# A change to a kernel

A Trainium2 kernel in raw Bass. Each change is traced through the code before it is run; then its result is given, and at the end why.

## The inputs

The reference program's inputs, by name, type and shape:

~~~text
x: float32 [64, 32, 512]
ctx_768: float32 [64, 257, 384]
L0_xattn_Wq: float32 [512, 1024]
L0_xattn_Wk: float32 [384, 1024]
L0_xattn_Wv: float32 [384, 1024]
L0_xattn_Wo: float32 [1024, 512]
L0_xattn_bo: float32 [512]
L0_attn_Wq: float32 [512, 1024]
L0_attn_Wk: float32 [512, 1024]
L0_attn_Wv: float32 [512, 1024]
L0_attn_Wo: float32 [1024, 512]
L0_attn_rel_bias_emb: float32 [32, 16]
L0_ffn_clip_x: float32 [1]
L0_ffn_clip_down: float32 [1]
L0_ffn_w_gate: float32 [1408, 512]
L0_ffn_w_up: float32 [1408, 512]
L0_ffn_w_down: float32 [512, 1408]
~~~

## The kernel

This version passes the check below. Parts that the changes do not touch are left out, as marked.

~~~python
from contextlib import ExitStack
import concourse.bass as bass
import numpy as np
from concourse import mybir
ALU = mybir.AluOpType
ACT = mybir.ActivationFunctionType
F32 = mybir.dt.float32
F32R = mybir.dt.float32r
BF16 = mybir.dt.bfloat16
I32 = mybir.dt.int32
AX_X = mybir.AxisListType.X
P = 128
EPS = 1e-5
RSQRT_SEED = 0x5F3759DF
ROUND = 1.5 * 2.0 ** 23
BUCKETS = 32
class Places:
    def __init__(self, nc, at):
        self.nc, self.at, self.end, self.where = nc, at, nc.sbuf_usable_end, {}
    def __call__(self, name, shape, dtype):
        size = int(np.prod(shape[1:])) * mybir.dt.size(dtype)
        self.where[name] = self.at
        t = self.nc.alloc_sbuf_tensor_at(name, shape, dtype, offset=self.at)
        self.at += -(-size // 32) * 32
        assert self.at <= self.end, (name, self.at, self.end)
        return t
# ... lines 27 to 68 left out
def bucket_one_hot(queries, keys, copies, together):
    hot = np.zeros((together, BUCKETS, keys // together, copies * queries), np.float32)
    half, exact = BUCKETS // 2, BUCKETS // 4
    for q in range(queries):
        for k in range(keys):
            far = abs(k - q)
            n = far
            if far >= exact:
                n = exact
                while n < half - 1 and far * far >= exact * exact << (n + 1 - exact):
# ... lines 79 to 84 stand in the diff
    chunk = 0
    for s in range(4):
        for j in range(8):
            if j:
                u.append((("Q", s, j), ("q0", "q1")[j % 2]))
# ... lines 90 to 97 stand in the diff
        u += [(("V2", s, 0, 1), "q1"), (("V2", s, 1, 0), "q0"), (("V2", s, 1, 1), "q1")]
        for i in range(4):
# ... lines 100 to 111 left out
            if i == 1:
                u.append((("V2", s, 3, 1), "q1"))
    return u
# ... lines 115 to 124 stand in the diff
def numbered(units):
    seen, out = {}, {}
    for unit, bank in units:
# ... lines 128 to 130 left out
def build_kernel(nc, x, ctx_768, Wq, Wk, Wv, Wo, bo, a_Wq, a_Wk, a_Wv, a_Wo, rel_emb, clip_x, clip_down,
                 w_gate, w_up, w_down, out):
    NB, SQ, D = x.shape
    SK, DC = ctx_768.shape[1:]
    INNER = Wq.shape[1]
    HEADS, DH = 16, 64
    assert INNER == HEADS * DH and SQ == 32 and SK == 2 * P + 1
    TOK = NB * SQ
    TILES = TOK // P
    KD, KC, KI = D // P, DC // P, INNER // P
    SKP = SK + 1
    QSCALE = 1.0 / 8.0
    HID = w_gate.shape[0]
    FC = HID // P
    NCH = TOK // 512
# ... lines 146 to 151 left out
    with ctx:
        def sem(name):
            return ctx.enter_context(nc.semaphore(name))
        BANKS = ["s0", "s1", "t0", "t1", "o0", "o1", "q0", "q1"]
# ... lines 156 to 160 left out
        sb = Places(nc, base)
        ident = sb("ident", [P, P], F32)
        zero = sb("zero", [P, 1], F32)
        ident16 = sb("ident16", [P, P], BF16)
# ... lines 165 to 175 left out
        GROUP = 4
        GROUPS = TILES // GROUP
# ... lines 178 to 205 left out
        sb = Places(nc, STAGED)
# ... lines 207 to 217 left out
        sb.at = max(sb.at, early.at)
# ... lines 219 to 229 left out
        sb = Places(nc, PHASES)
# ... lines 231 to 243 left out
        q2 = [sb(f"q2_{i}", [P, GROUP, P], F32) for i in range(2)]
        k2 = [sb(f"k2_{i}", [P, GROUP, P], F32) for i in range(2)]
# ... lines 246 to 255 stand in the diff
        xnT2 = sb("xnT2", [P, 2, KD, GROUP, P], F32R)
        mx2 = sb("mx2", [P, GROUP, HEADS], F32)
        sum2 = sb("sum2", [P, HEADS], F32)
        wrow = sb("wrow", [P, 8], F32)
# ... lines 260 to 292 stand in the diff
        s_wk = sem("wk_loaded")
# ... lines 294 to 299 left out
        s_out = sem("out_stored")
# ... lines 301 to 318 left out
        s_wclamp = sem("gate_up_clamped")
# ... lines 320 to 327 stand in the diff
        s_hscaled = sem("hidden_scaled")
        s_xscaled = sem("x_scaled")
        s_hround = sem("hidden_rounded")
        s_seen = sem("bank_seen")
        s_clip = sem("clips_loaded")
        s_step3 = sem("vector_step_ffn")
# ... lines 334 to 336 left out
        s_wide = sem("down_scales_wide")
# ... lines 338 to 356 left out
        s_ln2 = sem("output_norm_step")
        s_wgu = sem("gate_up_chunk_stored")
        s_wguback = sem("gate_up_back")
# ... lines 360 to 369 left out
        class Stage:
            def __init__(self, start, sections):
                self.sections, self.end = {}, dict(start)
                for name, units, t0, turns in sections:
                    places, per = numbered(units)[0], total((units, 1))
                    at = {b: self.end[b] - per[b] * t0 for b in BANKS}
                    self.sections[name] = (places, per, at)
                    self.end = {b: self.end[b] + per[b] * turns for b in BANKS}
            def __call__(self, unit, t=0, section="first"):
                places, _, _ = self.sections[section]
                b, n = places[unit]
                return b, self.before(b, t, section, n)
            def before(self, b, t, section, n=0):
                _, per, at = self.sections[section]
                return per[b] * t + (at[b] + n)
        PLAN1 = [("project", project_units(), 0, 1), ("first", cross_units("first"), 0, 1),
                 ("loop", cross_units("loop"), 1, TILES - 2), ("last", cross_units("last"), TILES - 1, 1),
                 ("tail", tail_units(), TILES, 1)]
# ... lines 388 to 399 stand in the diff
        def flat(ap):
            return ap.rearrange("p k n -> p (k n)")
        def empty(pe, place):
            b, n = place
            pe.wait_ge(drained[b], n + 1)
            return bank[b], filled[b]
        def full(eng, place):
            b, n = place
            eng.wait_ge(filled[b], n + 1)
            return bank[b], drained[b]
        def taken(eng, place):
            b, n = place
            eng.wait_ge(drained[b], n + 2)
# ... lines 413 to 680 left out
        def act_cross_tile(act, t, section):
# ... lines 682 to 693 left out
            for b in range(4):
# ... lines 695 to 717 left out
                    ctxT(b, 1)
# ... lines 719 to 724 stand in the diff
                if after:
# ... lines 726 to 733 stand in the diff
                act_probsT(act, t, 0, k, section)
# ... lines 735 to 746 left out
        class Chain:
            def __init__(self, dve, done, counter=s_dve):
                self.dve, self.done, self.n, self.counter = dve, done, 0, counter
            def step(self, ins):
                ins.then_inc(self.counter, 1)
                self.n += 1
            def link(self, ins):
                self.step(ins)
                self.dve.wait_ge(self.counter, self.done + self.n)
# ... lines 756 to 762 left out
        def rsqrt_of(ch, stats, ln, tiles):
            V = nc.vector
            def stat(i):
                return stats[:, tiles, i:i + 1].rearrange("p t a -> p (t a)")
            mean, spread, var, half, r, y = (ln[:, i, tiles] for i in range(6))
            ch.step(V.tensor_tensor(mean, stat(1), stat(4), ALU.add))
            ch.step(V.tensor_tensor(spread, stat(1), stat(4), ALU.subtract))
            ch.link(V.tensor_tensor(var, stat(2), stat(5), ALU.add))
            ch.step(V.tensor_scalar(mean, mean, 0.5, None, ALU.mult))
            ch.link(V.scalar_tensor_tensor(spread, spread, 0.25, spread, ALU.mult, ALU.mult))
            ch.link(V.scalar_tensor_tensor(var, var, 1.0 / D, spread, ALU.mult, ALU.add))
            ch.link(V.tensor_scalar(var, var, EPS, None, ALU.add))
            ch.step(V.tensor_scalar(half, var, 0.5, None, ALU.mult))
            ch.link(V.tensor_scalar(r.bitcast(I32), var.bitcast(I32), -0.5, float(RSQRT_SEED), ALU.mult, ALU.add))
            for _ in range(3):
                ch.link(V.tensor_tensor(y, r, r, ALU.mult))
                ch.link(V.scalar_tensor_tensor(y, y, -1.0, half, ALU.mult, ALU.mult))
                ch.link(V.scalar_tensor_tensor(r, y, 1.5, r, ALU.add, ALU.mult))
# ... lines 781 to 810 left out
        def dve_qk_low(dve, t, rg, section=None):
# ... lines 812 to 878 left out
        def dve_cross_tile(dve, t, section):
# ... lines 880 to 893 left out
            for b in range(4):
# ... lines 895 to 928 left out
                    dve_attended(dve, t, b, 1, section)
# ... lines 930 to 935 stand in the diff
                    ctxT(b, 2)
# ... lines 937 to 940 left out
                if not more and b == 1:
                    dve_group_stats(dve, GROUPS, x_in2)
# ... lines 943 to 950 stand in the diff
                dve_probsT(dve, t, 0, k, section)
# ... lines 952 to 958 left out
        def pool_split(pool, t, b, section):
# ... lines 960 to 966 left out
            else:
                pool.wait_ge(filled["o1"], U1.before("o1", t, section))
            pool.wait_ge(s_ctx[i], 32 * t + 16 * (b // 2 + 1))
            G = nc.gpsimd
            G.tensor_tensor(flat(c_nat[i][:, 0, :, :]), flat(c_raw[i][:]), zero[:].to_broadcast([P, 2 * DC]),
                            ALU.add).then_inc(s_chi, 1)
# ... lines 973 to 1058 left out
        def rows(ap, t, ahead=0):
            later = ap[ahead * P:, :]
            return later[t * P:(t + 1) * P, :] if isinstance(t, int) else later[bass.ds(t * P, P), :]
# ... lines 1062 to 1064 left out
        def own(unit):
            return U2(unit, 0, "self")
# ... lines 1067 to 1126 left out
        def pe_self_out(pe, s, i):
# ... lines 1128 to 1131 left out
            for k in range(KI):
                if k % 4 == 0:
                    taken(pe, own(("A2", s, i, k // 4)))
                for part, moving in PARTS:
                    m = pe.matmul(ps[:], aT2[:, part, k, :], w[moving][:, k, :],
                                  start=(k, part, moving) == (0, 0, 0), stop=(k, part) == (KI - 1, 1))
# ... lines 1138 to 1151 stand in the diff
            pe.wait_ge(s_emb, 16 * (KPB + 1))
            ps, done = empty(pe, own(("BIAS",)))
# ... lines 1154 to 1181 left out
        def act_copy(act, place, out):
            ps, free = full(act, place)
            nc.scalar.activation(out, ps[:], ACT.Copy).then_inc(free, 1)
# ... lines 1185 to 1193 left out
        def act_self_attended(act, s, i):
            for n in range(2):
                act_high(act, own(("A2", s, i, n)), flat(aT2[:, 0, 4 * n:4 * n + 4, :]), cols(512))
        def act_exp(act, s, i):
# ... lines 1198 to 1207 stand in the diff
        def act_weight(act, name):
            act.wait_ge(s_w2[name], 16)
            for raw_, high in zip(halves(w2_raw[name]), halves(w2_high[name])):
                nc.scalar.activation(high, raw_, ACT.Copy).then_inc(s_whigh, 1)
        def act_self_all(act):
            ps, free = full(act, own(("BIAS",)))
            nc.scalar.activation(bias[:].rearrange("p h k -> p k h"), ps[:].rearrange("p (k h) -> p k h", h=HEADS),
                                 ACT.Copy).then_inc(free, 1)
            for s in range(GROUPS):
                for j in range(8):
                    if j:
                        act_self_q(act, s, j)
                    act_self_k(act, s, j)
                    if s == 0 and j == 4:
# ... lines 1222 to 1236 stand in the diff
                act_self_v(act, s, 2, 1)
                act_exp(act, s, 3)
# ... lines 1239 to 1253 left out
        def dve_self_scores(dve, s, j):
            if (s, j) == (0, 0):
                taken(dve, own(("BIAS",)))
            for par in range(2):
                head = 2 * j + par
                ps, free = full(dve, own(("SC", s, j, par)))
                nc.vector.tensor_tensor(pr2[:, :, head, :], ps[:, 0:GROUP * SQ].rearrange("p (t k) -> p t k", k=SQ),
                                        bias[:, head:head + 1, :].to_broadcast([P, GROUP, SQ]), ALU.add).then_inc(free, 1)
# ... lines 1262 to 1286 left out
        def dve_self_attended(dve, s, i):
            for n in range(2):
                own_low(dve, ("A2", s, i, n), flat(aT2[:, 1, 4 * n:4 * n + 4, :]), flat(aT2[:, 0, 4 * n:4 * n + 4, :]), cols(512))
        def dve_self_out(dve, s, i, ch2):
            V = nc.vector
            t = GROUP * s + i
            ps, free = full(dve, own(("WO2", s, i)))
            dve.wait_ge(s_xres, 16 * t + 16 * (TILES + 1))
            if t == 0:
                dve.wait_ge(s_out, 16 * (TILES + 1))
            if s and i == 0:
                dve.wait_ge(s_x3st, 16 * s)
# ... lines 1299 to 1309 stand in the diff
                if not last:
                    dve.wait_ge(s_out, 16 * t + 16 * (TILES + 2))
                V.tensor_scalar(dst, x_out4[:, i, :], out_ln[:, 0, i:i + 1], out_ln[:, 4, i:i + 1], ALU.subtract,
                                ALU.mult).then_inc(s_x3, 1)
            for i in range(tiles.start, tiles.stop):
                t = GROUP * s + i
                dst = xn3_all[:, t, :] if last else x_out4[:, i, :]
                dve.wait_ge(s_x3, t + 1)
                ch2.step(V.tensor_reduce(xmax[:, t:t + 1], dst, AX_X, ALU.max, apply_absolute_value=True))
        def clamp(data, inverse, out, link):
            V = nc.vector
            link(V.tensor_scalar(data, data, inverse, 127.0, ALU.mult, ALU.min))
            return V.tensor_scalar(out, data, -128.0, ROUND, ALU.max, ALU.add)
        def clamp_rounded(data):
# ... lines 1324 to 1329 stand in the diff
            ch.step(V.tensor_scalar(gu_wscale[:, :, c:c + 1], wrow[:, 2:4].rearrange("p (w a) -> p w a", a=1), 1.0,
                                    None, ALU.mult))
            ch.link(V.reciprocal(wrow[:, 4:6], wrow[:, 2:4]))
            for w in range(2):
                clamp(w_stage[:, w, :], wrow[:, 4 + w:5 + w], w_stage[:, w, :], ch.link).then_inc(s_wclamp, 1)
# ... lines 1335 to 1344 stand in the diff
                dve.wait_ge(s_whigh, 2 * "qkvo".index(name) + h + 1)
                nc.vector.tensor_tensor(low, raw_, high.bitcast(F32), ALU.subtract).then_inc(s_wlow, 1)
        def dve_self_all(dve):
            ch, ch2 = Chain(dve, 0, s_dve), Chain(dve, 0, s_ln2)
            for s in range(GROUPS):
                more = s < GROUPS - 1
                for j in range(8):
# ... lines 1352 to 1359 stand in the diff
                    if j == 4 and s == 0:
                        dve_weight(dve, "v")
                    if j == 5 and more:
# ... lines 1363 to 1372 stand in the diff
                dve_self_max(dve, s, 0, ch)
# ... lines 1374 to 1376 left out
                dve.wait_ge(s_wgu, 16 * sum(CHUNKS[:s + 1]))
# ... lines 1378 to 1380 left out
                dve_self_out(dve, s, 0, ch2)
# ... lines 1382 to 1409 stand in the diff
            for s in range(GROUPS):
                more = s < GROUPS - 1
                if more:
                    for i in range(GROUP):
                        full(sp, own(("XT", s, i)))
                    sp.wait_ge(s_out, 16 * (GROUP * (s + 2) + 1))
                    load_x1_group(sp, s + 1)
                sp.dma_start(x_res2[:], rows(x1_dram, GROUP * s)).then_inc(s_xres, 16)
                if s:
                    sp.wait_ge(s_x3, GROUP * s)
                    sp.wait_ge(s_ln2, (GROUP + 18 + GROUP) * s)
                    sp.dma_start(xn3_dram[s - 1], x_out4[:].rearrange("p t d -> p (t d)")).then_inc(s_x3st, 16)
                first = sum(CHUNKS[:s])
# ... lines 1423 to 1429 stand in the diff
                    taken(sp, own(("WO2", s, i)))
                    sp.dma_start(rows(x1_dram, t), x_out4[:, i, :]).then_inc(s_out, 16)
# ... lines 1432 to 1444 stand in the diff
        def pe_x(pe, half, n, section, turn):
# ... lines 1446 to 1452 left out
        def pe_gate_up(pe, n, section):
            for b in ("q0", "q1"):
                pe.wait_ge(drained[b], U3.before(b, n, section, 1))
            for i in range(FC):
                for w in range(2):
                    ps, done = empty(pe, U3(("GU"[w], i), n, section))
                    for k in range(KD):
                        m = pe.matmul(ps[:], wguT[:, i, w, k, :], xqT[:, k, bass.ds(n * 512, 512)],
                                      start=k == 0, stop=k == KD - 1)
# ... lines 1462 to 1494 stand in the diff
                if n < 2:
# ... lines 1496 to 1503 left out
        def act_x_scale(act, half, turn):
            later = xn3_all[:, 2 * half:, :]
            act.wait_ge(s_xround, 2 * turn + (half - 1))
            act.sem_inc(s_seen, 1)
            nc.scalar.activation(x_stage[:, tokens(half), :], later[:, bass.ds(4 * turn, 2), :], ACT.Copy,
                                 scale=tiny[:, 7:8], bias=ROUND).then_inc(s_xscaled, 1)
        def act_x_round(act, half, turn):
            act.wait_ge(s_xclamp, 2 * turn + (half + 1))
            nc.scalar.activation(xq_nat[:, tokens(half), :], x_stage[:, tokens(half), :], ACT.Copy,
                                 bias=-ROUND).then_inc(s_xround, 1)
        def act_x_take(act, half, n, section, turn):
            ps, free = full(act, U3(("XQ", half), n, section))
            act.sem_inc(s_seen, 1)
# ... lines 1517 to 1519 left out
            nc.scalar.activation(dst, bf16_blocks(ps, 2 * D).rearrange("p (k t) n -> p k (t n)", t=2),
                                 ACT.Copy).then_inc(free, 1)
        def act_gate_up(act, n, section):
            for i in range(FC):
                empty(act, U3(("U", i), n, section))
                ps, free = full(act, U3(("G", i), n, section))
                nc.scalar.activation(silu[i % 2][:], ps[:], ACT.Silu, scale=gu_scale[:, i:i + 1]).then_inc(free, 1)
                if section == "loop":
                    if i in (1, 3):
                        act_x_scale(act, i // 2, n + 1)
                    if i in (6, 8):
                        act_x_round(act, i // 2 - 3, n + 1)
                    if i == 9:
# ... lines 1533 to 1547 stand in the diff
                act_x_take(act, half, 0, "first", 0)
            act.wait_ge(s_gu, 1)
# ... lines 1550 to 1556 stand in the diff
                    if p < 2:
                        data = h_all[:, n, PIECES[p + 2][0]:PIECES[p + 2][1], :]
                        nc.scalar.activation(data, data, ACT.Copy, scale=tiny[:, 11:12], bias=ROUND).then_inc(s_hscaled, 1)
# ... lines 1560 to 1562 left out
                    nc.scalar.activation(hq[n % 2][:, i0:i1, :], h_all[:, n, i0:i1, :], ACT.Copy,
                                         bias=-ROUND).then_inc(s_hround, 1)
# ... lines 1565 to 1581 stand in the diff
                taken(dve, U3(("U", i), n, section))
                first = i + 1 - count
                return V.tensor_reduce(hmax[:, bass.ds(n, 1), first:i + 1],
                                       h_all[:, bass.ds(n, 1), first:i + 1, :], AX_X, ALU.max, apply_absolute_value=True)
            for i in range(FC):
                taken(dve, U3(("G", i), n, section))
                ps, free = full(dve, U3(("U", i), n, section))
                V.scalar_tensor_tensor(h_of(i), ps[:], gu_scale[:, FC + i:FC + i + 1], silu[i % 2][:], ALU.mult,
# ... lines 1590 to 1610 stand in the diff
            dve.wait_ge(s_amax_all, 1)
# ... lines 1612 to 1616 left out
            V.tensor_scalar(gu_scale[:], gu_wscale[:].rearrange("p w c -> p (w c)"), tiny[:, 6:7], None,
                            ALU.mult).then_inc(s_gu, 1)
            dve.wait_ge(s_gu, 1)
            assert ch.n == BEFORE_LOOP3
# ... lines 1621 to 1630 stand in the diff
            def outputs(k):
                for m in range(4):
                    ps, free = full(dve, U3(("DN", k, m), 0, "down"))
                    if k:
                        dve.wait_ge(s_o, 4 * (k - 1) + m + 1)
                    V.tensor_tensor(y_sb[m][:], ps[:], row[:], ALU.mult).then_inc(free, 1)
            for c in range(NCH):
                for p, (i0, i1) in enumerate(PIECES):
                    data = h_all[:, c, i0:i1, :]
                    if p < 2:
                        clamp(data, tiny[:, 11:12], data, ch.link).then_inc(s_hclamp, 1)
                    else:
# ... lines 1643 to 1649 stand in the diff
            outputs(NCH - 1)
        def pool_ffn(pool):
# ... lines 1652 to 1664 stand in the diff
            for k in range(NCH):
                for m in range(4):
# ... lines 1667 to 1669 left out
                    if 4 * k + m:
# ... lines 1671 to 1681 stand in the diff
            sp.dma_start(x2_all[:], x1_dram.rearrange("(t p) d -> p t d", p=P)).then_inc(s_x2, 16)
            for k in range(NCH):
                for m in range(4):
                    sp.wait_ge(s_o, 4 * k + m + 1)
                    sp.dma_start(rows(out_rows, 4 * k + m), o_sb[m][:]).then_inc(s_store[m], 16)
            for m in range(4):
                sp.wait_ge(s_store[m], 16 * NCH)
# ... lines 1689 to 1692 left out
            sp_cross_tile(sp, 0, "first")
            with sp.Fori(1, TILES - 1) as t:
                sp_cross_tile(sp, t, "loop")
            sp_cross_tile(sp, TILES - 1, "last")
# ... lines 1697 to 1703 left out
        def _(pool):
            G = nc.gpsimd
            G.memset(ident[:], 0.0).then_inc(s_pool, 1)
# ... lines 1707 to 1711 left out
            pool_cross_tile(pool, 0, "first")
            with pool.Fori(1, TILES - 1) as t:
                pool_cross_tile(pool, t, "loop")
            pool_cross_tile(pool, TILES - 1, "last")
# ... lines 1716 to 1727 left out
            pe_cross_tile(pe, 0, "first")
            with pe.Fori(1, TILES - 1) as t:
                pe_cross_tile(pe, t, "loop")
            pe_cross_tile(pe, TILES - 1, "last")
# ... lines 1732 to 1737 left out
            act_cross_tile(act, 0, "first")
            with act.Fori(1, TILES - 1) as t:
                act_cross_tile(act, t, "loop")
            act_cross_tile(act, TILES - 1, "last")
# ... lines 1742 to 1750 left out
            dve_cross_tile(dve, 0, "first")
            with dve.Fori(1, TILES - 1) as t:
                dve_cross_tile(dve, t, "loop")
            dve_cross_tile(dve, TILES - 1, "last")
# ... lines 1755 to 1760 left out
def kernel(**inputs):
# ... lines 1762 to 1767 left out
    for name in _INS:
        a = _np.ascontiguousarray(inputs[name])
        arrays[f"in_{name}_dram"] = a
        args.append(nc.dram_tensor(f"in_{name}_dram", a.shape, _mybir.dt.from_np(a.dtype), kind="ExternalInput").ap())
    shape = inputs['x'].shape
    args.append(nc.dram_tensor("out_0_dram", shape, _mybir.dt.float32, kind="ExternalOutput").ap())
# ... lines 1774 to 1776 left out
~~~

## The check

Each version is built for the chip and then run in the instruction-level simulator with its race detector on. The run must end, and the outputs must be finite and agree with the reference within bounds. A version can fail by a data race, a semaphore race, a deadlock, NaN or inf, wrong values, a read of memory that it has not written, or a refusal by the build. The simulator fills memory that was never written with NaN and refuses most reads of bytes that still belong to an earlier tile.

## Change 1, to the kernel above

~~~diff
--- before.py
+++ after.py
@@ -79,6 +79,7 @@
                     n += 1
             hot[k % together, n + half * (k > q), k // together, q::queries] = 1.0
     return hot.reshape(together * BUCKETS, keys // together, copies * queries)
+CHUNK_AT = (2, 4, 6, 7)
 def self_units(group_chunks):
     u = [(("XT", 0, i), ("s0", "s1", "t0", "t1")[i]) for i in range(4)]
     u += [(("Q", 0, 0), "q0"), (("BIAS",), "t0")]
@@ -90,8 +91,8 @@
             if j:
                 u += [(("SC", s, j - 1, par), ("s0", "s1")[par]) for par in range(2)]
             u.append((("K", s, j), ("o0", "o1")[j % 2]))
-            if j in (3, 5, 7) and (j - 3) // 2 < group_chunks[s]:
-                u.append((("GUT", chunk), "t1"))
+            if j in CHUNK_AT and CHUNK_AT.index(j) < group_chunks[s]:
+                u += [(("GUT", chunk), "t1")] if chunk < 11 else [(("DT", chunk - 11, 0), "t1"), (("DT", chunk - 11, 1), "t0")]
                 chunk += 1
         u.append((("V2", s, 0, 0), "q0"))
         u += [(("SC", s, 7, par), ("s0", "s1")[par]) for par in range(2)]
@@ -115,10 +116,10 @@
 def x_units():
     return [(("XQ", 0), "q0"), (("XQ", 1), "q1")]
 def gate_up_units(last=False):
-    u = [((w, i), (("s0", "s1"), ("o0", "o1"))[w == "U"][i % 2]) for i in range(11) for w in "GU"]
-    return u + [(("DT", 0), "t0"), (("DT", 1), "t1")] + (x_units() if not last else [])
+    u = [((w, i), (("s0", "s1", "t0"), ("o0", "o1", "t1"))[w == "U"][i % 3]) for i in range(11) for w in "GU"]
+    return u + (x_units() if not last else [])
 def down_units():
-    u = [(("ROW",), "s0")]
+    u = []
     for n in range(4):
         u += [(("DN", n, m), (("q0", "q1", "t0", "t1"), ("s0", "s1", "o0", "o1"))[n % 2][m]) for m in range(4)]
     return u
@@ -246,10 +247,14 @@
         pr2 = sb("pr2", [P, GROUP, HEADS, SQ], F32)
         pd2 = sb("pd2", [P, HEADS, P], F32)
         v2 = [sb(f"v2_{i}", [P, INNER], F32) for i in range(2)]
-        w_stage = nc.alloc_sbuf_tensor_at("w_stage", [P, 2, D], F32, offset=sb.at)
-        w_nat = nc.alloc_sbuf_tensor_at("w_nat", [P, 2, D], BF16, offset=sb.at + 2 * D * 4)
-        w_turned = nc.alloc_sbuf_tensor_at("w_turned", [P, 2 * KD, P], BF16, offset=sb.at + 2 * D * 6)
+        spare = Places(nc, sb.where["v2_1"])
+        w_stage = nc.alloc_sbuf_tensor_at("w_stage", [P, 2, D], F32, offset=spare.at)
+        wd_stage = spare("wd_stage", [P, HID], F32)
+        w_nat = nc.alloc_sbuf_tensor_at("w_nat", [P, 2, D], BF16, offset=spare.at)
+        wd_nat = spare("wd_nat", [P, HID], BF16)
+        w_turned = spare("w_turned", [P, FC, P], BF16)
         aT2 = sb("aT2", [P, 2, KI, P], F32R)
+        assert spare.at <= sb.at
         bias = sb("bias", [P, HEADS, SQ], F32)
         x_res2 = sb("x_res2", [P, D], F32)
         assert sb.at == CT0_AT
@@ -260,33 +265,31 @@
         out_stats = sb("out_stats", [P, GROUP, 6], F32)
         out_ln = sb("out_ln", [P, 6, GROUP], F32)
         gu_wscale = sb("gu_wscale", [P, 2, FC], F32)
+        down_scale = sb("down_scale", [P, NCH], F32)
         chosen = nc.alloc_sbuf_tensor_at("chosen", [P, SQ // KPB, P], F32, offset=CT1_AT)
         emb = nc.alloc_sbuf_tensor_at("emb", [P, KPB * HEADS], F32, offset=CT1_AT + P * SQ // KPB * 4)
         xn3_dram = nc.dram_tensor("normed_for_ffn", [GROUPS - 1, P, GROUP * D], F32, kind="Internal").ap()
+        wd_dram = nc.dram_tensor("down_turned", [KD, P, HID], BF16, kind="Internal").ap()
         wgu_dram = nc.dram_tensor("gate_up_turned", [FC, P, 2 * KD * P], BF16, kind="Internal").ap()
         x2_all = nc.alloc_sbuf_tensor_at("x2_all", [P, TILES, D], F32, offset=PHASES)
         sb = Places(nc, PHASES)
         xn3_all = sb("xn3_all", [P, TILES, D], F32)
         wguT = sb("wguT", [P, FC, 2, KD, P], BF16)
         h_all = sb("h_all", [P, NCH, FC, 512], F32)
-        wdT = sb("wdT", [P, FC, D], BF16)
+        wdT = sb("wdT", [P, KD, FC, P], BF16)
         xqT = sb("xqT", [P, KD, TOK], BF16)
         hq = [sb(f"hq{i}", [P, FC, 512], BF16) for i in range(2)]
         row = sb("row", [P, D], F32)
         gu_scale = sb("gu_scale", [P, 2 * FC], F32)
         hmax = sb("hmax", [P, NCH, FC], F32)
-        down = sb("down", [P, 4], F32)
-        down_scale = sb("down_scale", [P, NCH], F32)
+        sd_wide = sb("sd_wide", [P, KD, P], F32)
         assert sb.at <= CT0_AT + 2 * WIDE * KD * 4 and KD == NCH
         spare = Places(nc, sb.where["hq0"])
-        wd_stage = spare("wd_stage", [P, HID], F32)
-        wd_nat = spare("wd_nat", [P, HID], BF16)
         x_stage = spare("x_stage", [P, 4, D], F32)
         xq_nat = spare("xq_nat", [P, 4, D], BF16)
         assert spare.at <= sb.where["row"]
         spare = Places(nc, X_BUFS)
         silu = [spare(f"silu{i}", [P, 512], F32) for i in range(2)]
-        sd_wide = spare("sd_wide", [P, KD, P], F32)
         spare = Places(nc, sb.where["xqT"])
         y_sb = [spare(f"y_sb{i}", [P, D], F32) for i in range(4)]
         o_sb = [spare(f"o_sb{i}", [P, D], F32) for i in range(4)]
@@ -320,8 +323,6 @@
         s_wround = sem("gate_up_rounded")
         s_down_raw = sem("down_rows_loaded")
         s_dclamp = sem("down_clamped_above")
-        s_dmin = sem("down_clamped_below")
-        s_dround = sem("down_rounded")
         s_xclamp = sem("x_clamped")
         s_xround = sem("x_rounded")
         s_hclamp = sem("hidden_clamped")
@@ -388,12 +389,12 @@
         NONE = {b: 0 for b in BANKS}
         U1 = Stage(NONE, PLAN1)
         SPLIT1 = Stage(NONE, [(name, split_only(units), t0, turns) for name, units, t0, turns in PLAN1])
-        CHUNKS = (2, 3, 3, 3)
-        assert sum(CHUNKS) == FC
+        CHUNKS = (3, 4, 4, 4)
+        assert sum(CHUNKS) == FC + KD
         PLAN2 = [("self", self_units(CHUNKS), 0, 1)]
         U2 = Stage(U1.end, PLAN2)
         SPLIT2 = Stage(SPLIT1.end, [(name, split_only2(units), t0, turns) for name, units, t0, turns in PLAN2])
-        U3 = Stage(U2.end, [("first", x_units(), 0, 1),
+        U3 = Stage(U2.end, [("first", x_units() + [(("ROW",), "t0")], 0, 1),
                             ("loop", gate_up_units(), 0, NCH - 1),
                             ("last", gate_up_units(last=True), NCH - 1, 1),
                             ("down", down_units(), 0, 1)])
@@ -719,6 +720,8 @@
                 if section == "first" and b == 0:
                     act.wait_ge(s_remsum, 1)
                 act_last_scalars(act, b, 4 * t)
+                if b == 3 and not more:
+                    act_weight(act, "q")
                 if b == 3 and more:
                     act_qk_high(act, t + 1, 2)
                     act_qk_high(act, t + 1, 3)
@@ -726,8 +729,6 @@
                     ctxT(b, 2)
                 if section == "first" and b in (1, 2):
                     act_wo_high(act, b - 1)
-                if not more and b == 3:
-                    act_weight(act, "q")
         def act_cross_tail(act):
             t, section = TILES, "tail"
             for k in range(2):
@@ -930,6 +931,8 @@
                 if qk_next:
                     dve_qk_low(dve, t + 1, 2, section)
                     dve_qk_low(dve, t + 1, 3, section)
+                if not more and b == 3:
+                    dve_weight(dve, "q")
                 if b == 3 and begun:
                     dve_x_out(dve, t, section)
                 if after:
@@ -943,8 +946,6 @@
                     dve_group_rsqrt(dve, GROUPS)
                 if not more and b == 2:
                     dve_group_norm(dve, GROUPS, x_in2, x_in2)
-                if not more and b == 3:
-                    dve_weight(dve, "q")
         def dve_cross_tail(dve):
             t, section = TILES, "tail"
             for k in range(2):
@@ -1138,14 +1139,21 @@
             m.then_inc(done, 1)
         def pe_turn_weights(pe, c):
             pe.wait_ge(s_wround, c + 1)
+            if c >= FC:
+                for part, chunks in enumerate((range(8), range(8, FC))):
+                    ps, done = empty(pe, own(("DT", c - FC, part)))
+                    for k in chunks:
+                        m = pe.transpose(bf16_blocks(ps, 2 * D)[:, k % 8, :], wd_nat[:, k * P:(k + 1) * P], ident16[:])
+                    m.then_inc(done, 1)
+                return
             ps, done = empty(pe, own(("GUT", c)))
             for w in range(2):
                 for k in range(KD):
                     m = pe.transpose(bf16_blocks(ps, 2 * D)[:, KD * w + k, :], w_nat[:, w, k * P:(k + 1) * P], ident16[:])
             m.then_inc(done, 1)
         def chunk_at(s, j):
-            if j in (3, 5, 7) and (j - 3) // 2 < CHUNKS[s]:
-                return sum(CHUNKS[:s]) + (j - 3) // 2
+            if j in CHUNK_AT and CHUNK_AT.index(j) < CHUNKS[s]:
+                return sum(CHUNKS[:s]) + CHUNK_AT.index(j)
             return None
         def pe_self_all(pe):
             pe.wait_ge(s_id16, 1)
@@ -1198,10 +1206,17 @@
             act.wait_ge(s_shift, GROUP * s + i + 1)
             nc.scalar.activation(pr2[:, i, :, :], pr2[:, i, :, :], ACT.Exp).then_inc(s_exp, 1)
         def act_round_weights(act, c):
-            act.wait_ge(s_wclamp, 2 * c + 2)
-            if c:
+            if c > FC:
+                for part in range(2):
+                    full(act, own(("DT", c - FC - 1, part)))
+            elif c:
                 full(act, own(("GUT", c - 1)))
-            nc.scalar.activation(w_nat[:], w_stage[:], ACT.Copy, bias=-ROUND).then_inc(s_wround, 1)
+            if c < FC:
+                act.wait_ge(s_wclamp, 2 * c + 2)
+                nc.scalar.activation(w_nat[:], w_stage[:], ACT.Copy, bias=-ROUND).then_inc(s_wround, 1)
+            else:
+                act.wait_ge(s_dclamp, c - FC + 1)
+                nc.scalar.activation(wd_nat[:], wd_stage[:], ACT.Copy, bias=-ROUND).then_inc(s_wround, 1)
         def halves(ap):
             n = ap.shape[1] // 2
             return ap[:, 0:n, :], ap[:, n:, :]
@@ -1222,15 +1237,15 @@
                         act_weight(act, "v")
                     if s == 0 and j == 6:
                         act_weight(act, "o")
-                    if chunk_at(s, j + 1) is not None:
+                    if j < 7 and chunk_at(s, j + 1) is not None:
                         act_round_weights(act, chunk_at(s, j + 1))
                 act_self_v(act, s, 0, 0)
                 act_self_v(act, s, 0, 1)
                 act_exp(act, s, 0)
+                act.wait_ge(s_wgu, 16 * sum(CHUNKS[:s + 1]))
                 act_self_v(act, s, 1, 0)
                 act_exp(act, s, 1)
                 act_self_v(act, s, 1, 1)
-                act.wait_ge(s_wgu, 16 * sum(CHUNKS[:s + 1]))
                 act_self_attended(act, s, 0)
                 act_exp(act, s, 2)
                 act_self_v(act, s, 2, 0)
@@ -1299,11 +1314,12 @@
             V.tensor_tensor(x_out4[:, i, :], ps[:], x_res2[:], ALU.add).then_inc(free, 1)
             taken(dve, own(("WO2", s, i)))
             ch2.step(V.bn_stats(out_stats[:, i, :], x_out4[:, i, :]))
+        def dve_out_rsqrt(dve, tiles, ch2):
+            dve.wait_ge(s_ln2, ch2.n)
+            rsqrt_of(ch2, out_stats, out_ln, tiles)
         def dve_out_norm(dve, s, tiles, ch2):
             V = nc.vector
             last = s == GROUPS - 1
-            dve.wait_ge(s_ln2, ch2.n)
-            rsqrt_of(ch2, out_stats, out_ln, tiles)
             for i in range(tiles.start, tiles.stop):
                 t = GROUP * s + i
                 dst = xn3_all[:, t, :] if last else x_out4[:, i, :]
@@ -1324,6 +1340,15 @@
             return nc.vector.tensor_scalar(data, data, ROUND + 127.0, ROUND - 128.0, ALU.min, ALU.max)
         def dve_gate_up_weights(dve, c, ch):
             V = nc.vector
+            if c >= FC:
+                n = c - FC
+                dve.wait_ge(s_down_raw, 16 * n + 16)
+                ch.link(V.tensor_reduce(wrow[:, 0:1], wd_stage[:], AX_X, ALU.max, apply_absolute_value=True))
+                ch.link(V.tensor_scalar(wrow[:, 2:3], wrow[:, 0:1], 1.0 / 127.0, None, ALU.mult))
+                ch.step(V.tensor_scalar(down_scale[:, n:n + 1], wrow[:, 2:3], 1.0, None, ALU.mult))
+                ch.link(V.reciprocal(wrow[:, 4:5], wrow[:, 2:3]))
+                clamp(wd_stage[:], wrow[:, 4:5], wd_stage[:], ch.link).then_inc(s_dclamp, 1)
+                return
             dve.wait_ge(s_raw, 32 * c + 32)
             ch.link(V.tensor_reduce(wrow[:, 0:2], w_stage[:], AX_X, ALU.max, apply_absolute_value=True))
             ch.link(V.tensor_scalar(wrow[:, 2:4], wrow[:, 0:2], 1.0 / 127.0, None, ALU.mult))
@@ -1335,10 +1360,14 @@
         def bf16_blocks(ps, width):
             return ps[:].bitcast(BF16)[:, 0:width].rearrange("p (k n) -> p k n", n=P)
         def dve_turned(dve, c):
-            ps, free = full(dve, own(("GUT", c)))
             if c:
                 dve.wait_ge(s_wgu, 16 * c)
-            nc.vector.tensor_scalar(w_turned[:], bf16_blocks(ps, 2 * D), 1.0, None, ALU.mult).then_inc(free, 1)
+            units = [("GUT", c)] if c < FC else [("DT", c - FC, part) for part in range(2)]
+            for part, unit in enumerate(units):
+                ps, free = full(dve, own(unit))
+                k = FC - 8 if part else 8
+                nc.vector.tensor_scalar(w_turned[:, 8 * part:8 * part + k, :], bf16_blocks(ps, 2 * D)[:, 0:k, :], 1.0, None,
+                                        ALU.mult).then_inc(free, 1)
         def dve_weight(dve, name):
             for h in range(2):
                 raw_, high, low = (halves(a)[h] for a in (w2_raw[name], w2_high[name], w2_low[name]))
@@ -1352,8 +1381,11 @@
                     if j:
                         dve_self_scores(dve, s, j - 1)
                     if j == 0 and s:
+                        dve_out_rsqrt(dve, slice(0, GROUP), ch2)
                         dve_out_norm(dve, s - 1, slice(0, GROUP), ch2)
-                    if chunk_at(s, j + 1) is not None:
+                    if j in (3, 5, 7) and chunk_at(s, j - 1) is not None:
+                        dve_turned(dve, chunk_at(s, j - 1))
+                    if j < 7 and chunk_at(s, j + 1) is not None:
                         dve_gate_up_weights(dve, chunk_at(s, j + 1), ch)
                     if j == 3 and more:
                         dve_group_stats(dve, GROUPS + s + 1, x_in2)
@@ -1363,10 +1395,8 @@
                         dve_group_rsqrt(dve, GROUPS + s + 1)
                     if j == 7 and more:
                         dve_group_norm(dve, GROUPS + s + 1, x_in2, x_in2)
-                    if j == 7 and s == 0:
+                    if j == 6 and s == 0:
                         dve_weight(dve, "o")
-                    if j in (4, 6) and chunk_at(s, j - 1) is not None:
-                        dve_turned(dve, chunk_at(s, j - 1))
                 if chunk_at(s, 7) is not None:
                     dve_turned(dve, chunk_at(s, 7))
                 dve_self_scores(dve, s, 7)
@@ -1382,28 +1412,40 @@
                 dve_self_attended(dve, s, 1)
                 dve_self_probs(dve, s, 2, ch)
                 dve_self_out(dve, s, 1, ch2)
+                if not more:
+                    dve_out_rsqrt(dve, slice(0, 2), ch2)
                 dve_self_attended(dve, s, 2)
                 if more:
                     dve_self_x(dve, s + 1)
                 dve_self_probs(dve, s, 3, ch)
                 dve_self_out(dve, s, 2, ch2)
+                dve_self_attended(dve, s, 3)
                 if not more:
-                    dve_out_norm(dve, s, slice(0, 3), ch2)
-                dve_self_attended(dve, s, 3)
+                    dve_out_norm(dve, s, slice(0, 2), ch2)
+                    dve_out_rsqrt(dve, slice(2, 3), ch2)
                 dve_self_out(dve, s, 3, ch2)
                 if not more:
-                    dve_out_norm(dve, s, slice(3, 4), ch2)
+                    dve_out_rsqrt(dve, slice(3, 4), ch2)
+                    dve_out_norm(dve, s, slice(2, 4), ch2)
             dve.wait_ge(s_ln2, ch2.n)
         def load_x1_group(sp, s):
             sp.dma_start(x_in2[:], x1_dram[s * WIDE:(s + 1) * WIDE, :].rearrange("(t p) d -> p t d", p=P)).then_inc(s_xin, 16)
-        def load_gate_up(sp, c):
+        def load_chunk(sp, c):
+            if c >= FC:
+                sp.dma_start(wd_stage[:], rows(w_down, c - FC)).then_inc(s_down_raw, 16)
+                return
             for w, src in enumerate((w_gate, w_up)):
                 sp.dma_start(w_stage[:, w, :], rows(src, c)).then_inc(s_raw, 16)
         def store_turned(sp, c):
-            taken(sp, own(("GUT", c)))
-            sp.dma_start(wgu_dram[c], w_turned[:].rearrange("p k n -> p (k n)")).then_inc(s_wgu, 16)
+            if c < FC:
+                taken(sp, own(("GUT", c)))
+                sp.dma_start(wgu_dram[c], w_turned[:, 0:2 * KD, :].rearrange("p k n -> p (k n)")).then_inc(s_wgu, 16)
+            else:
+                for part in range(2):
+                    taken(sp, own(("DT", c - FC, part)))
+                sp.dma_start(wd_dram[c - FC], w_turned[:].rearrange("p k n -> p (k n)")).then_inc(s_wgu, 16)
         def sp_self_all(sp):
-            load_gate_up(sp, 0)
+            load_chunk(sp, 0)
             full(sp, own(("BIAS",)))
             load_w2(sp, "v")
             load_w2(sp, "o")
@@ -1423,7 +1465,7 @@
                 for c in range(first, first + CHUNKS[s]):
                     if c + 1 < first + CHUNKS[s]:
                         sp.wait_ge(s_wround, c + 1)
-                        load_gate_up(sp, c + 1)
+                        load_chunk(sp, c + 1)
                     store_turned(sp, c)
                 for i in range(GROUP):
                     t = GROUP * s + i
@@ -1432,13 +1474,14 @@
                     if i < GROUP - 1:
                         sp.dma_start(x_res2[:], rows(x1_dram, t + 1)).then_inc(s_xres, 16)
                     if not more and i == 0:
-                        sp.wait_ge(s_wgu, 16 * FC)
+                        sp.wait_ge(s_wgu, 16 * (FC + KD))
+                        sp.dma_start(wdT[:].rearrange("p c k n -> p c (k n)"), wd_dram.rearrange("c p n -> p c n")).then_inc(s_wguback, 16)
                         sp.dma_start(wguT[:].rearrange("p c w k n -> p c (w k n)"), wgu_dram.rearrange("c p n -> p c n")).then_inc(s_wguback, 16)
                         sp.wait_ge(s_x3st, 16 * (GROUPS - 1))
                         sp.dma_start(xn3_all[:, 0:GROUP * (GROUPS - 1), :].rearrange("p (s t) d -> p s (t d)", t=GROUP),
                                      xn3_dram.rearrange("s p n -> p s n")).then_inc(s_x3back, 16)
                 if more:
-                    load_gate_up(sp, first + CHUNKS[s])
+                    load_chunk(sp, first + CHUNKS[s])
         PIECES = ((0, 2), (2, 5), (5, 8), (8, FC))
         def tokens(half):
             return slice(2 * half, 2 * half + 2)
@@ -1462,33 +1505,24 @@
                     m.then_inc(done, 1)
                 if i in (8, 10) and section == "loop":
                     pe_x(pe, i // 2 - 4, n, section, n + 1)
-                if i == 10:
-                    pe.wait_ge(s_dround, n + 1)
-                    for part, chunks in enumerate((range(8), range(8, FC))):
-                        ps, done = empty(pe, U3(("DT", part), n, section))
-                        for k in chunks:
-                            m = pe.transpose(bf16_blocks(ps, 2 * D)[:, k % 8, :], wd_nat[:, k * P:(k + 1) * P], ident16[:])
-                        m.then_inc(done, 1)
         def pe_ffn(pe):
-            pe.wait_ge(s_wguback, 16)
+            pe.wait_ge(s_wide, 1)
+            ps, done = empty(pe, U3(("ROW",), 0, "first"))
+            for c in range(KD):
+                m = pe.matmul(ps[:, c * P:(c + 1) * P], sd_wide[:, c, :], ident[:], start=True, stop=True)
+            m.then_inc(done, 1)
+            pe.wait_ge(s_wguback, 32)
             for half in range(2):
                 pe_x(pe, half, 0, "first", 0)
             with pe.Fori(0, NCH - 1) as n:
                 pe_gate_up(pe, n, "loop")
             pe_gate_up(pe, NCH - 1, "last")
-            pe.wait_ge(s_wide, 1)
-            ps, done = empty(pe, U3(("ROW",), 0, "down"))
-            for c in range(KD):
-                m = pe.matmul(ps[:, c * P:(c + 1) * P], sd_wide[:, c, :], ident[:], start=True, stop=True)
-            m.then_inc(done, 1)
-            for part in range(2):
-                taken(pe, U3(("DT", part), NCH - 1, "last"))
             for n in range(NCH):
                 banks = [empty(pe, U3(("DN", n, m), 0, "down")) for m in range(4)]
                 def products(m, chunks):
                     ps, done = banks[m]
                     for i in chunks:
-                        out_ = pe.matmul(ps[:], hq[n % 2][:, i, m * P:(m + 1) * P], wdT[:, i, :], start=i == 0,
+                        out_ = pe.matmul(ps[:], hq[n % 2][:, i, m * P:(m + 1) * P], wdT[:, :, i, :], start=i == 0,
                                          stop=i == FC - 1)
                     if chunks[-1] == FC - 1:
                         out_.then_inc(done, 1)
@@ -1533,15 +1567,12 @@
                         act_x_take(act, 0, n, section, n + 1)
             if section == "loop":
                 act_x_take(act, 1, n, section, n + 1)
-            for part, chunks in enumerate((slice(0, 8), slice(8, FC))):
-                ps, free = full(act, U3(("DT", part), n, section))
-                act.sem_inc(s_seen, 1)
-                nc.scalar.activation(wdT[:, chunks, bass.ds(n * P, P)],
-                                     bf16_blocks(ps, 2 * D)[:, 0:chunks.stop - chunks.start, :], ACT.Copy).then_inc(free, 1)
         def act_ffn(act):
             act.wait_ge(s_clip, 32)
             nc.scalar.activation(tiny[:, 0:2], clips[:], ACT.Exp, scale=-1.0).then_inc(s_sig, 1)
+            act_copy(act, U3(("ROW",), 0, "first"), row[:])
             act.wait_ge(s_x3back, 16)
+            act.wait_ge(s_out, 16 + 32 * TILES)
             for half in range(2):
                 act_x_round(act, half, 0)
             for half in range(2):
@@ -1550,7 +1581,6 @@
             with act.Fori(0, NCH - 1) as n:
                 act_gate_up(act, n, "loop")
             act_gate_up(act, NCH - 1, "last")
-            act_copy(act, U3(("ROW",), 0, "down"), row[:])
             act.wait_ge(s_step3, HIDDEN_SCALE_AT)
             for n in range(NCH):
                 for p, (i0, i1) in enumerate(PIECES):
@@ -1565,17 +1595,8 @@
         def dve_x(dve, half, ch):
             data = xn3_all[:, 2 * half:2 * half + 2, :]
             clamp(data, tiny[:, 7:8], x_stage[:, tokens(half), :], ch.link).then_inc(s_xclamp, 1)
-        def dve_down_scales(dve, n, ch):
-            V = nc.vector
-            dve.wait_ge(s_down_raw, 16 * n + 16)
-            ch.link(V.tensor_reduce(down[:, 0:1], wd_stage[:], AX_X, ALU.max, apply_absolute_value=True))
-            ch.link(V.tensor_scalar(down[:, 1:2], down[:, 0:1], 1.0 / 127.0, None, ALU.mult))
-            ch.step(V.tensor_scalar(down_scale[:, bass.ds(n, 1)], down[:, 1:2], 1.0, None, ALU.mult))
-            ch.link(V.reciprocal(down[:, 2:3], down[:, 1:2]))
-        DOWN_STEPS = 4
         def dve_gate_up(dve, n, section):
             V = nc.vector
-            ch = Chain(dve, DOWN_STEPS * n + BEFORE_LOOP3, s_step3)
             def h_of(i):
                 return h_all[:, bass.ds(n, 1), i:i + 1, :].rearrange("p a b n -> p (a b n)")
             def h_max(i, count=2):
@@ -1590,21 +1611,18 @@
                                        ALU.mult).then_inc(free, 1)
                 if i and i % 2 == 0:
                     h_max(i - 1)
-                if i == 0:
-                    dve_down_scales(dve, n, ch)
-                if i == 2:
-                    V.tensor_scalar(wd_stage[:], wd_stage[:], down[:, 2:3], 127.0, ALU.mult, ALU.min).then_inc(s_dclamp, 1)
                 if i in (4, 6) and section == "loop":
                     half = i // 2 - 2
                     dve.wait_ge(s_xscaled, 2 * n + (half + 1))
                     clamp_rounded(x_stage[:, tokens(half), :]).then_inc(s_xclamp, 1)
             h_max(FC - 1, 1).then_inc(s_hmax, 1)
         BEFORE_LOOP3 = 6
-        HIDDEN_SCALE_AT = BEFORE_LOOP3 + DOWN_STEPS * NCH + 2
+        HIDDEN_SCALE_AT = BEFORE_LOOP3 + 2
         def dve_ffn(dve):
             V = nc.vector
             ch = Chain(dve, 0, s_step3)
             V.tensor_reduce(tiny[:, 4:5], xmax[:], AX_X, ALU.max).then_inc(s_amax, 1)
+            V.tensor_copy(sd_wide[:], down_scale[:].rearrange("p (c a) -> p c a", a=1).to_broadcast([P, KD, P])).then_inc(s_wide, 1)
             dve.wait_ge(s_sig, 1)
             ch.link(V.tensor_scalar(tiny[:, 2:4], tiny[:, 0:2], 1.0, None, ALU.add))
             ch.link(V.reciprocal(tiny[:, 2:4], tiny[:, 2:4]))
@@ -1621,10 +1639,9 @@
             with dve.Fori(0, NCH - 1) as n:
                 dve_gate_up(dve, n, "loop")
             dve_gate_up(dve, NCH - 1, "last")
-            ch = Chain(dve, BEFORE_LOOP3 + DOWN_STEPS * NCH, s_step3)
+            ch = Chain(dve, BEFORE_LOOP3, s_step3)
             dve.wait_ge(s_hmax, NCH)
             V.tensor_reduce(tiny[:, 8:9], hmax[:].rearrange("p a b -> p (a b)"), AX_X, ALU.max).then_inc(s_amax, 1)
-            V.tensor_copy(sd_wide[:], down_scale[:].rearrange("p (c a) -> p c a", a=1).to_broadcast([P, KD, P])).then_inc(s_wide, 1)
             dve.wait_ge(s_amax_all, 2)
             ch.link(V.tensor_scalar(tiny[:, 10:11], tiny[:, 9:10], tiny[:, 3:4], 1.0 / 127.0, ALU.mult, ALU.mult))
             ch.link(V.reciprocal(tiny[:, 11:12], tiny[:, 10:11]))
@@ -1643,7 +1660,7 @@
                         dve.wait_ge(s_hscaled, 2 * c + p - 1)
                         clamp_rounded(data).then_inc(s_hclamp, 1)
                 if c == 0:
-                    taken(dve, U3(("ROW",), 0, "down"))
+                    taken(dve, U3(("ROW",), 0, "first"))
                     ch.link(V.tensor_scalar(row[:], row[:], tiny[:, 10:11], None, ALU.mult))
                 else:
                     outputs(c - 1)
@@ -1652,13 +1669,6 @@
             G = nc.gpsimd
             pool.wait_ge(s_amax, 1)
             G.partition_all_reduce(tiny[:, 5:6], tiny[:, 4:5], P, bass.bass_isa.ReduceOp.max).then_inc(s_amax_all, 1)
-            with pool.Fori(0, NCH) as n:
-                pool.wait_ge(s_dclamp, n + 1)
-                pool.sem_inc(s_seen, 1)
-                G.tensor_scalar(wd_stage[:], wd_stage[:], -128.0, ROUND, ALU.max, ALU.add).then_inc(s_dmin, 1)
-                pool.wait_ge(s_dmin, n + 1)
-                pool.sem_inc(s_seen, 1)
-                G.tensor_scalar(wd_nat[:], wd_stage[:], -ROUND, None, ALU.add).then_inc(s_dround, 1)
             pool.wait_ge(s_amax, 2)
             G.partition_all_reduce(tiny[:, 9:10], tiny[:, 8:9], P, bass.bass_isa.ReduceOp.max).then_inc(s_amax_all, 1)
             pool.wait_ge(s_x2, 16)
@@ -1671,11 +1681,6 @@
                         pool.wait_ge(s_o, 4 * k + m)
                     G.tensor_tensor(o_sb[m][:], y_sb[m][:], x2_all[:, 4 * k + m, :], ALU.add).then_inc(s_o, 1)
         def sp_ffn(sp):
-            taken(sp, own(("WO2", GROUPS - 1, GROUP - 1)))
-            sp.dma_start(wd_stage[:], rows(w_down, 0)).then_inc(s_down_raw, 16)
-            with sp.Fori(0, NCH - 1) as n:
-                sp.wait_ge(s_dround, n + 1)
-                sp.dma_start(wd_stage[:], rows(w_down, n, 1)).then_inc(s_down_raw, 16)
             sp.wait_ge(s_out, 16 + 32 * TILES)
             sp.wait_ge(s_xscaled, 2 * (NCH - 1))
             sp.wait_ge(s_xclamp, 2)
~~~

### Trace

1. The diff, hunk by hunk.
 - `CHUNK_AT` puts turned weight chunks at j = 2, 4, 6, 7. Chunks 11 to 14 are `DT` pairs in banks t1 and t0.
 - `gate_up_units` rotates G over s0, s1, t0 and U over o0, o1, t1. `ROW` moves to "first", bank t0.
 - `w_stage`, `wd_stage`, `w_nat`, `wd_nat` and `w_turned` are placed from `v2_1` on. `wdT` becomes `[P, KD, FC, P]`. `sd_wide` leaves X_BUFS for the end of the FFN layout, and `down_scale` moves into the persistent tail.
 - `s_dmin` and `s_dround` go. `CHUNKS` becomes (3, 4, 4, 4).
 - `act_weight("q")` and `dve_weight("q")` move earlier inside b == 3.
 - The chunk helpers gain a w_down arm. ScalarE's `s_wgu` wait moves ahead of `act_self_v(act, s, 1, 0)`.
 - The output norm splits into rsqrt and norm. SP stores `wd_dram` and reads it back into `wdT` during the last group. The w_down work leaves the FFN on all engines.

2. Sizes. `KD == NCH` is asserted, and `WIDE` rows fill `x_in2` with GROUP tiles, so WIDE = 512. FC = 11 by the old sum of CHUNKS, and `w_stage` as `[P, 2, D]` turns into 2·KD blocks. The ROW bank holds KD·P fp32 and is copied to `row` of D, so D = 512 fits one 2 KiB bank. With KD = NCH = 4, TOK = 2048, TILES = 16, HID = 1408. New CHUNKS sum to 15 = 11 + 4.

3. Do the staged buffers fit? `w_stage` takes 4096 B inside `wd_stage`'s 5632 B. `wd_nat` takes 2816 and `w_turned` 2816, 11264 in all. `v2_1` (4096) plus `aT2` (8192) give 12288. The assert holds.

4. Is `v2_1` overwritten while chunks use it? Its next writer is `act_self_v(act, s, 1, 0)`, now after `act.wait_ge(s_wgu, 16 * sum(CHUNKS[:s + 1]))`, which means every store of the group has landed, and with it every read of staging. The next group's load follows `taken(sp, own(("WO2", s, i)))` for i = 3, which is behind the last attended product, since matmuls complete in order. Closed. The first load's neighbours in the cross phase lie in left-out lines.

5. Chunk pipeline, group 0, chunks 0, 1, 2 at j = 2, 4, 6. VectorE clamps c0 at j = 1, drains it at j = 3, clamps c1 at j = 3, drains at 5, clamps c2 at 5, drains at 7. In group 1 (chunks 3 to 6), chunk 6 sits at j = 7: VectorE clamps it at j = 6 after SP loads it on `s_wround >= 6`, given by ScalarE at j = 5. SP first stores chunk 4, drained at j = 5. PE's chunk 6 needs t1 drained of chunk 5, done at j = 7 before the scheduled post-loop drain. No cycle appears.

6. The w_down arm. ScalarE at c = 12 waits both parts of `DT` 0 before rewriting `wd_nat`. At c = 11 it waits `GUT` 10 before writing bytes distinct from `w_nat`'s last use. `w_turned[:, 8:11]` takes the three blocks of part 1. The order of `s_wgu`, one store at a time, is kept by `dve.wait_ge(s_wgu, 16 * c)`. Closed.

7. rsqrt counts. One `rsqrt_of` has 9 + 9 = 18 chain steps, so the `(GROUP + 18 + GROUP) * s` that SP waits for is unchanged for the first three groups. The last group runs three rsqrts, and the final wait uses `ch2.n`. Norms only move later. Closed.

8. The FFN steps. `HIDDEN_SCALE_AT` = 6 + 2, matching the removed four steps per turn. `s_wguback` gets 32 from two DMAs and PE waits for 32, the full total. `wdT[:, :, i, :]` is 4 by 128 columns, 512 in all, with `wd_dram[c]` laid out `[P, HID]`. The values agree with the old transpose.

9. `wdT` has a new writer: `sp.dma_start(wdT[:]...)` at `not more and i == 0`, in the middle of group 3. Which self-phase bytes lie there? FFN offsets from PHASES: `xn3_all` 0 to 32768, `wguT` to 55296, `h_all` (4·11·512·4 = 90112) to 145408, `wdT` to 156672.

10. Self-phase offsets count back from C = CT0_AT − PHASES: `x_res2` and `bias` 2048 each, `aT2` 8192, `v2` 8192, `pd2` 8192, `pr2` 8192. So `pr2` starts at C − 36864. The FFN assert bounds C below: `xqT` ends at 173056, `hq` at 195584, `row` at 197632, `gu_scale` 96, `hmax` 192, `sd_wide` 2048, total 199968 ≤ C + 16384, so C ≥ 183584.

11. Upper bound on C. The Trainium skill's SBUF page gives about 208 KiB usable, 212992 B. After C come `xnT2` 16384 and about 670 B of small tiles. X_BUFS cannot lie inside the FFN layout, since `silu` is live beside it, and formerly held 6144 B with `sd_wide`. The identities and `zero` take 800. Hence C ≤ about 188.9 KB. Clearing `wdT` would need C − 36864 ≥ 156672, that is C ≥ 193536. So `wdT` overlaps `pr2` under that limit. At C = 184320, for example, `pr2` is 147456 to 155648, wholly inside `wdT`, and the first 1024 B of `pd2` are too.

12. Is `pr2` dead when the DMA starts? SP's waits before it are `taken(WO2, 3, 0)`, the store issue, and `s_wgu >= 240`, which was already met before V2 of i = 1. VectorE frees WO2(3, 0) in `dve_self_out(dve, s, 0, ch2)`, and only afterwards runs `dve_self_probs(dve, s, 2, ch)` and `(dve, s, 3, ch)`. ScalarE runs `act_exp(act, s, 2)` and `act_exp(act, s, 3)` in place on `pr2[:, i]`, with no wait on `s_wguback`. At the highest C, `pr2[:, 2]` begins at about 156160, still below 156672. The body of `dve_self_probs` is left out, but `act_exp`'s result in `pr2` must be consumed after it.

13. Could the old readback shield this? `wguT` ends at 55296, far below `pr2`. The old `wdT` was written by ScalarE in the FFN, after all attention work. The early DMA is new, and the FFN's own waits are too late to order it.

14. Weighing. Chunk order, counters, banks and staging close. The early read of `wd_dram` into `wdT` lands on probabilities of the last group's tiles 2 and 3 with no ordering against ScalarE's and VectorE's accesses. The placement depends on left-out offsets, bounded in steps 10 and 11. The forecast is an unordered SBUF access reported as a data race, ahead of any wrong numbers.

Verdict before the run: it fails with a data race (chance of passing: 31 in 100).

### Result

The version failed with a data race.

~~~text
RaceCondition: Single-core race (core 0)
WRITE(wdT_140) without proper synchronization with prior op READ(pd2_115) which is PE instruction #9688, but this WRITE is only synchronized with PE instructions through #9675. The current op is SDMA packets on HWDGE queue of SP (qSPDynamicHW) engines 0,1,2,3,4,5,6,7,8,9,10,11,12,13,14,15 (#241 on engine 0).
Prior Instruction I-7088 :  PE Matmult wait:S[drained_s0]>=212 out=[dt.float32@psum_s0_set:[[512, 64], [1, 128]]] in=[dt.float32@pd2_115_set:[[2048, 128], [1, 128]], dt.float32@v2_1_117_set:[[1024, 128], [1, 64]]] start_tensor_calc=True stop_tensor_calc=True tile_size=(128, 64) tile_position=(0, 0) 
Current Instruction I-661 :  SP DMACopy wait:S[gate_up_chunk_stored]>=240 out=[dt.bfloat16@wdT_140_set:[[5632, 128], [1408, 4], [1, 1408]]] in=[dt.bfloat16@down_turned_set:[[1408, 128], [180224, 4], [1, 1408]]] queue=qSPDynamicHW mode=Copy oob_is_err=True cce_op=AluOpType.bypass single_packet=False ant_dge_precooked=True  update:S[gate_up_back]+=16
~~~

## Trying a fix

Steps 9 to 14 place this fault: the readback queued at `i == 0` overlaps live attention bytes. The message names `pd2`, whose first bytes step 11 found inside `wdT`: PE #9688 still reads it, while the `>=240` write covers PE only through #9675. The write must follow `WO2` 3, 3.

~~~diff
--- before.py
+++ after.py
@@ -1476,5 +1476,4 @@
                     if not more and i == 0:
                         sp.wait_ge(s_wgu, 16 * (FC + KD))
-                        sp.dma_start(wdT[:].rearrange("p c k n -> p c (k n)"), wd_dram.rearrange("c p n -> p c n")).then_inc(s_wguback, 16)
                         sp.dma_start(wguT[:].rearrange("p c w k n -> p c (w k n)"), wgu_dram.rearrange("c p n -> p c n")).then_inc(s_wguback, 16)
                         sp.wait_ge(s_x3st, 16 * (GROUPS - 1))
@@ -1483,4 +1482,6 @@
                 if more:
                     load_chunk(sp, first + CHUNKS[s])
+                else:
+                    sp.dma_start(wdT[:].rearrange("p c k n -> p c (k n)"), wd_dram.rearrange("c p n -> p c n")).then_inc(s_wguback, 16)
         PIECES = ((0, 2), (2, 5), (5, 8), (8, FC))
         def tokens(half):
~~~

After the last turn SP has passed `taken` for `WO2` 3, 3. VectorE's release follows PE's last output product, so all reads of `pd2`, `pr2`, `q2` and `k2` are behind the write. The two readbacks still total 32, and PE waits for that before the FFN. No bytes move and no wait is added. The remaining risk is a second fault hidden by this one, in the FFN's earlier `sd_wide` and `row` writes or its new bank turns; it weighs less than the closed ordering. Chance of passing: 80 in 100.

The patched version failed with a data race.

~~~text
RaceCondition: Single-core race (core 0)
WRITE(silu0_150) without proper synchronization with prior op READ(silu0_150) which is DVE instruction #2210, but this WRITE is only synchronized with DVE instructions through #2209.
Prior Instruction I-11771 : DVE TensorScalarPtr out=[dt.float32@h_all_139_set:R[DVE_tmp_11769][[22528, 128], [1, 512]]] in=[dt.float32@psum_o0_set:[[512, 128], [1, 512]], dt.float32@gu_scale_145_set+11:[[22, 128], [1, 1]], dt.float32@silu0_150_set:[[512, 128], [1, 512]]] op0=AluOpType.mult reverse0=False op1=AluOpType.mult reverse1=False apply_transpose=False is_tensor_scalar_addr=False is_scalar_tensor_tensor=True is_tensor_tensor_scan=False negate_second_output=False  update:S[drained_o0]++1
[cut]
~~~

### A second try, on top of the first

The first fault is gone; the run now stops in the FFN on another that it hid. DVE #2210, `gu_scale` offset 11, is the product for `i = 0`: it reads `silu0` and frees bank `o0`. The racing write is covered through #2209 only; its instruction is cut. `act_gate_up` guards `silu[i % 2]` by `empty(act, U3(("U", i), n, section))`. With two U banks that proved product `i - 2` done. The changed `gate_up_units` uses `i % 3`, so it proves only `i - 3`: `i = 2` waits on `t1`, not on `o0`, and rewrites `silu0`. A repair needs buffers in step with the banks, turn wrap included. `silu[i % 3]` is last read by product 9, 10 or 8, whose bank is the one waited on. A third tile takes the 2048 bytes `sd_wide` left in `X_BUFS`, and the rotation stays.

~~~diff
--- before.py
+++ after.py
@@ -290,5 +290,5 @@
         assert spare.at <= sb.where["row"]
         spare = Places(nc, X_BUFS)
-        silu = [spare(f"silu{i}", [P, 512], F32) for i in range(2)]
+        silu = [spare(f"silu{i}", [P, 512], F32) for i in range(3)]
         spare = Places(nc, sb.where["xqT"])
         y_sb = [spare(f"y_sb{i}", [P, D], F32) for i in range(4)]
@@ -1559,5 +1559,5 @@
                 empty(act, U3(("U", i), n, section))
                 ps, free = full(act, U3(("G", i), n, section))
-                nc.scalar.activation(silu[i % 2][:], ps[:], ACT.Silu, scale=gu_scale[:, i:i + 1]).then_inc(free, 1)
+                nc.scalar.activation(silu[i % 3][:], ps[:], ACT.Silu, scale=gu_scale[:, i:i + 1]).then_inc(free, 1)
                 if section == "loop":
                     if i in (1, 3):
@@ -1609,5 +1609,5 @@
                 taken(dve, U3(("G", i), n, section))
                 ps, free = full(dve, U3(("U", i), n, section))
-                V.scalar_tensor_tensor(h_of(i), ps[:], gu_scale[:, FC + i:FC + i + 1], silu[i % 2][:], ALU.mult,
+                V.scalar_tensor_tensor(h_of(i), ps[:], gu_scale[:, FC + i:FC + i + 1], silu[i % 3][:], ALU.mult,
                                        ALU.mult).then_inc(free, 1)
                 if i and i % 2 == 0:
~~~

Each buffer is now rewritten only after the product that last read it has freed the U bank being waited on, also from turn to turn. Writer and reader use the same index, and no count changes. Space stays at 6144 bytes in `X_BUFS`, as with two buffers and the old `sd_wide`. The risk left is a further hidden fault in the loop's tail or the down products, whose banks and step counts recount correctly, so passing is likely. Chance of passing: 86 in 100.

The patched version passed the check.

The run confirms both orderings in the simulator; the patched version was not run on a chip. It cures both faults. It gives up the `wdT` readback's overlap with the last group's later turns. "The write must follow `WO2` 3, 3" is too strong: the last attended products suffice. "A repair needs buffers in step with the banks" is too: with two tiles, a wait for the product that last read the tile would also do. Within a turn that is product `i - 2`, but for `i = 0` of a later turn it is product 10 of the turn before, since 11 is odd. The first try says that the reads "are behind the write"; it is the write that comes behind the reads. PE's place for its last attended product, ahead of `WO2` 3, 3, stands in left-out lines.

## Why change 1 failed

A write into shared bytes has to follow their last read. In the passing kernel, ScalarE filled `wdT` in `act_gate_up`, behind PE's FFN transposes and so behind its attention products.

The second rule is that a buffer guarded by a bank's drain count alone, with no other wait behind its last reader, may be rewritten only if that count covers the buffer's last reader. Before the change, two U banks and two `silu` tiles turned together.

A chip can be harmed too, though this was not run: the Trainium skill's architecture overview says that engines synchronize only through semaphores and calls unsynchronized access to the same memory a real hazard. In the failing version no wait holds either write behind those reads, so weights can replace probabilities.

The trace in hindsight. Steps 9 to 12 decided the first fault. They stressed `pr2`; the reported victim is `pd2`, which step 11 also placed under `wdT`. Step 14 names "ScalarE's and VectorE's accesses", but the reported access is a PE read. The result settles step 11's open placement. The upper bound there and the body of `dve_self_probs` in step 12 rested on left-out lines.

Step 6 is false where it says "bytes distinct from `w_nat`'s last use". `w_nat` and `wd_nat` start at the same offset; the wait on GUT 10 protects them.

Step 14 closes "counters, banks and staging" too early: step 1 listed the three-bank rotation, but no step checked `silu[i % 2]` against it. The run of the first try reported that race, and with three tiles the patched version passed.

To carry over. When a load into a later phase's buffer is moved earlier, compute its byte range against the buffers still live and find the wait behind their last reader on every engine. When a bank rotation grows, recheck each buffer that relied on its drain count.
